# FFN weight dequantisation: negated zero points kept in fp32, loaded first, with integer weights added by an accumulating DMA; negation moved from GpSimd to ScalarE

A Trainium2 kernel in raw Bass, reviewed for correctness before it was run.

## The reference

~~~python
import numpy as np
import jax
import jax.numpy as jnp
def _softmax(x, axis=-1):
    return jax.nn.softmax(x, axis=axis)
def _gelu(x):
    return jax.nn.gelu(x, approximate=True)
def _silu(x):
    return jax.nn.silu(x)
def _sigmoid(x):
    return jax.nn.sigmoid(x)
def _layernorm(x, axis=-1, eps=1e-05):
    m = jnp.mean(x, axis=axis, keepdims=True)
    v = jnp.var(x, axis=axis, keepdims=True)
    return (x - m) / jnp.sqrt(v + eps)
def _scatter_add(tgt, idx, src, axis=0):
    return tgt.at[idx].add(src)
def _segment_sum(src, seg, n):
    return jax.ops.segment_sum(src, seg, n)
kernel_name = 'mk_xattn_ffn_d2_seqx_r8_1f17cd'
def setup_inputs(seed: int=0):
    np.random.seed(seed)
    _w = jnp.asarray
    def _rec_inputs():
        import jax
        import jax.numpy as jnp
        _rk = jax.random.key(seed)
        x = -7.109e-05 + 0.9999 * jax.random.normal(jax.random.fold_in(_rk, 1), (8, 128, 512), jnp.float32)
        _lenS = 128 - jax.random.randint(jax.random.fold_in(_rk, 7), (8,), 0, max(1, 128 // 4) + 1, jnp.int32)
        _lenS2 = 128 - jax.random.randint(jax.random.fold_in(_rk, 8), (8,), 0, max(1, 128 // 4) + 1, jnp.int32)
        _ctx_4096P = jax.random.normal(jax.random.fold_in(_rk, 11), (8, 16, 512), jnp.float32)
        _ctx_4096c = jax.random.dirichlet(jax.random.fold_in(_rk, 511), 0.3 * jnp.ones((16,), jnp.float32), (8, 128))
        _ctx_4096t = jnp.einsum('bsk,bkd->bsd', _ctx_4096c, _ctx_4096P)
        _ctx_4096t = _ctx_4096t * jax.lax.rsqrt(jnp.mean(jnp.square(_ctx_4096t)) + 1e-12) * 0.953939
        ctx_4096 = -2.6191e-05 + 0.999952 * (_ctx_4096t + 0.3 * jax.random.normal(jax.random.fold_in(_rk, 611), (8, 128, 512), jnp.float32))
        _validS = jnp.arange(128)[None, :] < _lenS[:, None]
        _validS2 = jnp.arange(128)[None, :] < _lenS2[:, None]
        _causal = jnp.tril(jnp.ones((128, 128), dtype=bool))
        mask_1x1xSxS2_ff0 = jnp.where(jnp.ones((1, 1, 128, 128), dtype=bool), 0.0, -1000000000.0).astype(jnp.float32)
        return (x, ctx_4096, mask_1x1xSxS2_ff0)
    x, ctx_4096, mask_1x1xSxS2_ff0 = _rec_inputs()
    def _L0_xattn_setup():
        import jax, jax.numpy as jnp
        import numpy as np
        TEXT_DIM = 512
        FEATURE_DIM = 512
        def _xavier_uniform(key, shape):
            fan_in, fan_out = (shape[1], shape[0])
            limit = float(np.sqrt(6.0 / (fan_in + fan_out)))
            return jax.random.uniform(key, shape, jnp.float32, -limit, limit)
        key = jax.random.key(seed)
        k1, k2, k3, k4 = jax.random.split(key, 4)
        text = jax.random.normal(k1, (8, 256, TEXT_DIM), jnp.float32)
        features = jax.random.normal(k2, (8, 72, FEATURE_DIM), jnp.float32)
        Wq = _xavier_uniform(k3, (FEATURE_DIM, TEXT_DIM))
        bq = jnp.zeros((FEATURE_DIM,), jnp.float32)
        Wk = _xavier_uniform(k4, (FEATURE_DIM, FEATURE_DIM))
        bk = jnp.zeros((FEATURE_DIM,), jnp.float32)
        return {'text': text, 'features': features, 'Wq': Wq, 'bq': bq, 'Wk': Wk, 'bk': bk}
    _L0_xattn_all = _L0_xattn_setup()
    _L0_xattn_in = {k: v for k, v in _L0_xattn_all.items() if k in ('Wq', 'bq', 'Wk', 'bk')}
    del _L0_xattn_all
    def _L0_ffn_setup():
        import jax, jax.numpy as jnp
        import numpy as np
        RANKS = (8, 16, 32, 64)
        TOPK = 1
        SCALING = 1.0 / 4
        key = jax.random.key(seed)
        ks = jax.random.split(key, 7)
        D_IN, D_OUT, MAX_R, N_RANKS = (512, 512, 64, len(RANKS))
        B_, S_ = (4, 256)
        return {'hidden_states': jax.random.normal(ks[0], (B_, S_, D_IN), jnp.float32), 'W': jax.random.normal(ks[1], (D_OUT, D_IN), jnp.float32) * 0.02, 'b': jax.random.normal(ks[2], (D_OUT,), jnp.float32) * 0.02, 'A': jax.random.normal(ks[3], (MAX_R, D_IN), jnp.float32) * 0.02, 'B': jnp.zeros((D_OUT, MAX_R), jnp.float32) + jax.random.normal(ks[4], (D_OUT, MAX_R), jnp.float32) * 0.02, 'gate_w': jax.random.normal(ks[5], (N_RANKS, D_IN), jnp.float32) * 0.02, 'gate_b': jax.random.normal(ks[6], (N_RANKS,), jnp.float32) * 0.02}
    _L0_ffn_all = _L0_ffn_setup()
    _L0_ffn_in = {k: v for k, v in _L0_ffn_all.items() if k in ('W', 'b', 'A', 'B', 'gate_w', 'gate_b')}
    del _L0_ffn_all
    def _L1_xattn_setup():
        import jax, jax.numpy as jnp
        import numpy as np
        NUM_HEADS = 32
        NUM_KV_HEADS = 8
        HEAD_DIM = 128
        HIDDEN = 512
        EPS = 1e-05
        def rmsnorm(x, w, eps=EPS):
            xf = x.astype(jnp.float32)
            var = jnp.mean(xf * xf, axis=-1, keepdims=True)
            return w * (xf * jax.lax.rsqrt(var + eps)).astype(x.dtype)
        key = jax.random.key(seed)
        ks = jax.random.split(key, 10)
        B, Q, KV = (1, 128, 6404)
        s = 1.0 / np.sqrt(HIDDEN)
        return {'hidden_states': jax.random.normal(ks[0], (B, Q, HIDDEN), jnp.float32), 'cross_attention_states': jax.random.normal(ks[1], (B, KV, HIDDEN), jnp.float32), 'attention_mask': jnp.zeros((B, 1, Q, KV), jnp.float32), 'q_proj_w': jax.random.normal(ks[2], (NUM_HEADS * HEAD_DIM, HIDDEN), jnp.float32) * s, 'k_proj_w': jax.random.normal(ks[3], (NUM_KV_HEADS * HEAD_DIM, HIDDEN), jnp.float32) * s, 'v_proj_w': jax.random.normal(ks[4], (NUM_KV_HEADS * HEAD_DIM, HIDDEN), jnp.float32) * s, 'o_proj_w': jax.random.normal(ks[5], (HIDDEN, NUM_HEADS * HEAD_DIM), jnp.float32) * s, 'q_norm_w': jnp.ones((HEAD_DIM,), jnp.float32), 'k_norm_w': jnp.ones((HEAD_DIM,), jnp.float32)}
    _L1_xattn_all = _L1_xattn_setup()
    _L1_xattn_in = {k: v for k, v in _L1_xattn_all.items() if k in ('q_proj_w', 'k_proj_w', 'v_proj_w', 'o_proj_w', 'q_norm_w', 'k_norm_w')}
    del _L1_xattn_all
    def _L1_ffn_setup():
        import jax, jax.numpy as jnp
        import numpy as np
        GROUP_SIZE = 128
        def dequantize(imatrix, scales, zeros, group_size, out_dtype):
            rs = jnp.repeat(scales, group_size, axis=0)
            rz = jnp.repeat(zeros, group_size, axis=0)
            return ((imatrix.astype(rs.dtype) - rz.astype(rs.dtype)) * rs).astype(out_dtype)
        key = jax.random.key(seed)
        ks = jax.random.split(key, 10)
        H, I, G = (512, 1792, GROUP_SIZE)
        B, S = (4, 256)
        x = jax.random.normal(ks[0], (B, S, H), dtype=jnp.float32)
        gate_w = jax.random.randint(ks[1], (H, I), 0, 16, dtype=jnp.int32)
        gate_z = jax.random.randint(ks[2], (H // G, I), 0, 16, dtype=jnp.int32)
        gate_s = jax.random.uniform(ks[3], (H // G, I), dtype=jnp.float32) * 0.01
        up_w = jax.random.randint(ks[4], (H, I), 0, 16, dtype=jnp.int32)
        up_z = jax.random.randint(ks[5], (H // G, I), 0, 16, dtype=jnp.int32)
        up_s = jax.random.uniform(ks[6], (H // G, I), dtype=jnp.float32) * 0.01
        down_w = jax.random.randint(ks[7], (I, H), 0, 16, dtype=jnp.int32)
        down_z = jax.random.randint(ks[8], (I // G, H), 0, 16, dtype=jnp.int32)
        down_s = jax.random.uniform(ks[9], (I // G, H), dtype=jnp.float32) * 0.01
        return {'x': x, 'gate_w': gate_w, 'gate_z': gate_z, 'gate_s': gate_s, 'up_w': up_w, 'up_z': up_z, 'up_s': up_s, 'down_w': down_w, 'down_z': down_z, 'down_s': down_s}
    _L1_ffn_all = _L1_ffn_setup()
    _L1_ffn_in = {k: v for k, v in _L1_ffn_all.items() if k in ('gate_w', 'gate_z', 'gate_s', 'up_w', 'up_z', 'up_s', 'down_w', 'down_z', 'down_s')}
    del _L1_ffn_all
    return {'x': x, 'ctx_4096': ctx_4096, 'mask_1x1xSxS2_ff0': mask_1x1xSxS2_ff0, 'L0_xattn_Wq': _L0_xattn_in['Wq'], 'L0_xattn_bq': _L0_xattn_in['bq'], 'L0_xattn_Wk': _L0_xattn_in['Wk'], 'L0_xattn_bk': _L0_xattn_in['bk'], 'L0_ffn_W': _L0_ffn_in['W'], 'L0_ffn_b': _L0_ffn_in['b'], 'L0_ffn_A': _L0_ffn_in['A'], 'L0_ffn_B': _L0_ffn_in['B'], 'L0_ffn_gate_w': _L0_ffn_in['gate_w'], 'L0_ffn_gate_b': _L0_ffn_in['gate_b'], 'L1_xattn_q_proj_w': _L1_xattn_in['q_proj_w'], 'L1_xattn_k_proj_w': _L1_xattn_in['k_proj_w'], 'L1_xattn_v_proj_w': _L1_xattn_in['v_proj_w'], 'L1_xattn_o_proj_w': _L1_xattn_in['o_proj_w'], 'L1_xattn_q_norm_w': _L1_xattn_in['q_norm_w'], 'L1_xattn_k_norm_w': _L1_xattn_in['k_norm_w'], 'L1_ffn_gate_w': _L1_ffn_in['gate_w'], 'L1_ffn_gate_z': _L1_ffn_in['gate_z'], 'L1_ffn_gate_s': _L1_ffn_in['gate_s'], 'L1_ffn_up_w': _L1_ffn_in['up_w'], 'L1_ffn_up_z': _L1_ffn_in['up_z'], 'L1_ffn_up_s': _L1_ffn_in['up_s'], 'L1_ffn_down_w': _L1_ffn_in['down_w'], 'L1_ffn_down_z': _L1_ffn_in['down_z'], 'L1_ffn_down_s': _L1_ffn_in['down_s']}
def reference(x, ctx_4096, mask_1x1xSxS2_ff0, L0_xattn_Wq, L0_xattn_bq, L0_xattn_Wk, L0_xattn_bk, L0_ffn_W, L0_ffn_b, L0_ffn_A, L0_ffn_B, L0_ffn_gate_w, L0_ffn_gate_b, L1_xattn_q_proj_w, L1_xattn_k_proj_w, L1_xattn_v_proj_w, L1_xattn_o_proj_w, L1_xattn_q_norm_w, L1_xattn_k_norm_w, L1_ffn_gate_w, L1_ffn_gate_z, L1_ffn_gate_s, L1_ffn_up_w, L1_ffn_up_z, L1_ffn_up_s, L1_ffn_down_w, L1_ffn_down_z, L1_ffn_down_s):
    import jax
    import jax.numpy as jnp
    def _L0_xattn_ref(text, features, Wq, bq, Wk, bk):
        import jax, jax.numpy as jnp
        import numpy as np
        TEXT_DIM = 512
        FEATURE_DIM = 512
        def _xavier_uniform(key, shape):
            fan_in, fan_out = (shape[1], shape[0])
            limit = float(np.sqrt(6.0 / (fan_in + fan_out)))
            return jax.random.uniform(key, shape, jnp.float32, -limit, limit)
        Q = jnp.einsum('btx,dx->btd', text, Wq) + bq
        K = jnp.einsum('bpx,dx->bpd', features, Wk) + bk
        scale = 1.0 / jnp.sqrt(jnp.asarray(K.shape[-1], K.dtype))
        scores = jnp.einsum('btd,bpd->btp', Q, K) * scale
        attn = jax.nn.softmax(scores, axis=-1)
        attended = jnp.einsum('btp,bpd->btd', attn, features)
        return attended
    def _L0_ffn_ref(hidden_states, W, b, A, B, gate_w, gate_b):
        import jax, jax.numpy as jnp
        import numpy as np
        RANKS = (8, 16, 32, 64)
        TOPK = 1
        SCALING = 1.0 / 4
        bsz, seq, d_in = hidden_states.shape
        out = jnp.einsum('bsd,od->bso', hidden_states, W) + b
        x = hidden_states.reshape(-1, d_in)
        scores = x @ gate_w.T + gate_b
        probs = jax.nn.softmax(scores, axis=-1)
        routing_weights, selected = jax.lax.top_k(probs, TOPK)
        routing_weights = routing_weights / jnp.sum(routing_weights, axis=-1, keepdims=True)
        lora_outputs = jnp.stack([x @ A[:r, :].T @ B[:, :r].T for r in RANKS], axis=1)
        sel = jnp.take_along_axis(lora_outputs, selected[:, :, None], axis=1)
        final = jnp.sum(sel * routing_weights[:, :, None], axis=1)
        return out + final.reshape(bsz, seq, -1)
    def _L1_xattn_ref(hidden_states, cross_attention_states, attention_mask, q_proj_w, k_proj_w, v_proj_w, o_proj_w, q_norm_w, k_norm_w):
        import jax, jax.numpy as jnp
        import numpy as np
        NUM_HEADS = 32
        NUM_KV_HEADS = 8
        HEAD_DIM = 128
        HIDDEN = 512
        EPS = 1e-05
        def rmsnorm(x, w, eps=EPS):
            xf = x.astype(jnp.float32)
            var = jnp.mean(xf * xf, axis=-1, keepdims=True)
            return w * (xf * jax.lax.rsqrt(var + eps)).astype(x.dtype)
        B, Q, _ = hidden_states.shape
        KV = cross_attention_states.shape[1]
        n_rep = NUM_HEADS // NUM_KV_HEADS
        q = (hidden_states @ q_proj_w.T).reshape(B, Q, NUM_HEADS, HEAD_DIM).transpose(0, 2, 1, 3)
        k = (cross_attention_states @ k_proj_w.T).reshape(B, KV, NUM_KV_HEADS, HEAD_DIM).transpose(0, 2, 1, 3)
        v = (cross_attention_states @ v_proj_w.T).reshape(B, KV, NUM_KV_HEADS, HEAD_DIM).transpose(0, 2, 1, 3)
        q = rmsnorm(q, q_norm_w)
        k = jnp.repeat(k, n_rep, axis=1)
        v = jnp.repeat(v, n_rep, axis=1)
        k = rmsnorm(k, k_norm_w)
        scale = 1.0 / np.sqrt(HEAD_DIM)
        scores = jnp.einsum('bhqd,bhkd->bhqk', q, k) * scale + attention_mask
        attn = jax.nn.softmax(scores.astype(jnp.float32), axis=-1).astype(q.dtype)
        out = jnp.einsum('bhqk,bhkd->bhqd', attn, v)
        out = out.transpose(0, 2, 1, 3).reshape(B, Q, NUM_HEADS * HEAD_DIM)
        return out @ o_proj_w.T
    def _L1_ffn_ref(x, gate_w, gate_z, gate_s, up_w, up_z, up_s, down_w, down_z, down_s):
        import jax, jax.numpy as jnp
        import numpy as np
        GROUP_SIZE = 128
        def dequantize(imatrix, scales, zeros, group_size, out_dtype):
            rs = jnp.repeat(scales, group_size, axis=0)
            rz = jnp.repeat(zeros, group_size, axis=0)
            return ((imatrix.astype(rs.dtype) - rz.astype(rs.dtype)) * rs).astype(out_dtype)
        dt = x.dtype
        gate_proj = dequantize(gate_w, gate_s, gate_z, GROUP_SIZE, dt)
        up_proj = dequantize(up_w, up_s, up_z, GROUP_SIZE, dt)
        down_proj = dequantize(down_w, down_s, down_z, GROUP_SIZE, dt)
        gate = jax.nn.silu(jnp.dot(x, gate_proj))
        up = jnp.dot(x, up_proj)
        return jnp.dot(gate * up, down_proj)
    x = x + _L0_xattn_ref(_layernorm(x, axis=-1), ctx_4096, L0_xattn_Wq, L0_xattn_bq, L0_xattn_Wk, L0_xattn_bk)
    x = x + _L0_ffn_ref(_layernorm(x, axis=-1), L0_ffn_W, L0_ffn_b, L0_ffn_A, L0_ffn_B, L0_ffn_gate_w, L0_ffn_gate_b)
    x = x + _L1_xattn_ref(_layernorm(x, axis=-1), ctx_4096, mask_1x1xSxS2_ff0, L1_xattn_q_proj_w, L1_xattn_k_proj_w, L1_xattn_v_proj_w, L1_xattn_o_proj_w, L1_xattn_q_norm_w, L1_xattn_k_norm_w)
    x = x + _L1_ffn_ref(_layernorm(x, axis=-1), L1_ffn_gate_w, L1_ffn_gate_z, L1_ffn_gate_s, L1_ffn_up_w, L1_ffn_up_z, L1_ffn_up_s, L1_ffn_down_w, L1_ffn_down_z, L1_ffn_down_s)
    return x
_drawn_inputs = setup_inputs
def setup_inputs(seed=0):
    import zlib
    import numpy as np
    out = dict(_drawn_inputs(seed))
    spreads = {'L0_xattn_bq': (0.0, 0.581),
     'L0_xattn_bk': (0.0, 0.8),
     'L1_xattn_q_norm_w': (1.0, 0.2),
     'L1_xattn_k_norm_w': (1.0, 0.2)}
    factors = {'L0_ffn_b': 4.759, 'L0_ffn_gate_w': 3.141, 'L0_ffn_gate_b': 8.0}
    for name, (base, spread) in spreads.items():
        noise = np.random.default_rng([zlib.crc32(name.encode()), seed]).standard_normal(out[name].shape)
        drawn = base * np.exp(spread * noise) if base else spread * noise
        out[name] = jnp.asarray(drawn.astype(out[name].dtype))
    for name, factor in factors.items():
        out[name] = (out[name] * factor).astype(out[name].dtype)
    return out
~~~

## The kernel before

This version passed the check below.

Parts that the change does not touch are left out, as marked.

~~~python
from contextlib import ExitStack
import concourse.bass as bass
from concourse import mybir
F32 = mybir.dt.float32
F32R = mybir.dt.float32r
I32 = mybir.dt.int32
ALU = mybir.AluOpType
ACT = mybir.ActivationFunctionType
AX_X = mybir.AxisListType.X
P = 128
T = 8
HALF = T // 2
D = 512
KT = D // P
TOK = T * P
NKV = 8
REP = 4
RANKS = (8, 16, 32, 64)
RMAX = RANKS[-1]
NR = len(RANKS)
F = 1792
UNITS = F // P
EPS = 1e-5
SCALE0 = 1.0 / float(D) ** 0.5
SCALE1 = 1.0 / float(P) ** 0.5
RING = 4
FIRST = 8
WQ0, WKEY, WFFN, WVAL = 12, 16, 24, 28
WGRP = 36
LEAD = 6
PLAG = 3
LATE = 10
WARM = 3
STEPS = NKV * T
DONE = T + STEPS
BODY = 2 * T
DRAIN = STEPS - 7
TURNED = STEPS - 3
def cross_attention_ffn(nc, x, ctx, ctxT, wk0, wq0, bqk, wkey, wffn, wval, agT, bTb, gate_b, norm_w, mask,
                        wqo, ffn_w, ffn_z, ffn_s, out):
    with ExitStack() as stack:
        def sb(name, shape, dt=F32):
            return stack.enter_context(nc.sbuf_tensor(name, shape, dt))
        def sem(name):
            return stack.enter_context(nc.semaphore(name))
# ... lines 46 to 76 left out
        rstd = sb("rstd", [P, T])
        ssq = sb("ssq", [P, 2, REP])
        msq = sb("msq", [P, 2, REP])
        rms = sb("rms", [P, 4, REP])
        nmax = sb("nmax", [P, T])
        rsum = sb("rsum", [P, T])
        rinv = sb("rinv", [P, T])
        sc = sb("sc", [P, T, NR])
        pmax = sb("pmax", [P, T, NR])
        ind = sb("ind", [P, T, NR - 1])
        scr = nc.dram_tensor("block_bounce", (2, KT, 32, KT, 2 * P), F32, kind="Internal").ap()
        key_scr = nc.dram_tensor("key_bounce", (4, KT, 32, KT, P), F32, kind="Internal").ap()
        norm = tb[:].rearrange("p (a n) -> p a n", a=2)
        score, sq = land[:, 0, 0:D], land[:, 0, D:2 * D]
        def raw_slot(i):
            return raw[:, i, :] if i < 2 else land[:, 1, (i - 2) * D:(i - 1) * D]
        QUART = KT * TOK
        q0T = kv[:, 0:QUART].rearrange("p (m n) -> p m n", m=KT)
        k0T = kv[:, QUART:2 * QUART].rearrange("p (m n) -> p m n", m=KT)
        ctxn = kv[:, 2 * QUART:3 * QUART].rearrange("p (b n) -> p b n", b=T)
        xnT32 = kv[:, 3 * QUART:4 * QUART].rearrange("p (m n) -> p m n", m=KT)
        zneg_scr = nc.dram_tensor("negated_zeros", (UNITS, 3 * D), I32, kind="Internal").ap()
        zero, zneg = (kv[:, 2 * QUART + k * UNITS * 3 * D // P:2 * QUART + (k + 1) * UNITS * 3 * D // P].bitcast(I32)
                      for k in range(2))
        def zeros_flat(ap):
            return ap.rearrange("u n -> (u n)").rearrange("(p c) -> p c", p=P)
        o = 2 * QUART
        hs_rows = kv[:, o:o + T * 2 * RMAX].rearrange("p (b n) -> p b n", b=T)
        hs = kv[:, o:o + T * 2 * RMAX].rearrange("p (b s n) -> p b s n", b=T, s=2)
        o += T * 2 * RMAX
        b_raw, bias_raw = kv[:, o:o + D], kv[:, o + D:o + 2 * D]
        o += 2 * D
        ag_sb = kv[:, o:o + KT * (RMAX + NR)].rearrange("p (m n) -> p m n", m=KT)
        b_twice, b_low = aoT_hi, aoT_lo
        hm_split = (probT_hi, probT_lo)
        LOWS = slice(RMAX, P)
        def hm_ones(h):
            return xnT_hi[:, h, 0:D]
        BIAS_LO = slice(RMAX + 32, P)
        def key_tile(m, e):
            pairs = kv[:, 0:2 * QUART].rearrange("p (g t b c) -> p g t b c", g=NKV // 2, t=T, b=KT)
            return pairs[:, m // T * 2 + e, m % T]
        def key_columns(pr, e, t):
            cols = kv[:, bass.ds(pr * 2 * TOK + t * 2 * P, 2 * P)]
            return cols.rearrange("p (b c) -> p b c", b=KT)[:, :, e * 32:(e + 1) * 32]
        val = kv[:, 2 * QUART:4 * QUART]
        UW = 3 * D
        GATE, UP, DOWN = (slice(k * D, (k + 1) * D) for k in range(3))
        SLOTS = 4
        def unit_raw(n):
            a = n % SLOTS * UW
            return kv[:, a:a + UW]
# ... lines 129 to 133 left out
        hidden = tb[:]
        def unit_w(par, part):
            return split[:, 1 - par, part * D:(part + 1) * D]
        def unit_h(par, part):
            a = (2 * par + part) * TOK
            return split[:, 2:4, :].rearrange("p b n -> p (b n)")[:, a:a + TOK]
        def wbuf(b, part):
            return split[:, b, part * KT * D:(part + 1) * KT * D].rearrange("p (m n) -> p m n", m=KT)
        def ctxT_half(h, part):
            return wbuf(2 + h, part)
        def ctxT_tile(t, part, k):
            return ctxT_half(t // HALF, part)[:, k, (t % HALF) * P:(t % HALF + 1) * P]
        KQ_BANK = (0, 1, 2, 3, 6, 7)
        PV_BANK = (2, 3, 0, 1)
        KEY_BANK = (6, 7, 4, 5)
        DENSE_BANK = (0, 1, 2, 3, 6, 7, 0, 1)
        WQ_BUF, WO_BUF = (1, 0), (2, 3)
        def spare(a, n):
            return split[:, 1, UW + a:UW + a + n]
        def attended(i, part):
            if i > DRAIN and i % 2 == 0:
                return spare(part * D, D)
            return (aoT_hi, aoT_lo)[part][:]
        def probs(i, part):
            if i > DRAIN + 2 and i % 2 == 0:
                return spare((2 + part) * D, D)
            return (probT_hi, probT_lo)[part][:]
        def step_values(i, part):
            if i > DRAIN + 2 and i % 2 == 0:
                return spare(4 * D + part * P, P)
# ... lines 164 to 170 left out
        def value_tile(i):
            a = i % T * NKV * P + i // T * P
            return val[:, a:a + P]
        def chunk_dst(c, part):
            if c < WQ0:
                k, h = c // 3, c % 3 - 1
# ... lines 177 to 193 left out
        p0T = (headT, prob)
        def as32(ap):
            return ap.bitcast(F32)
        def heads(ap):
            return ap.rearrange("p (h n) -> p h n", h=REP)
        def over(col, n):
# ... lines 200 to 212 left out
        LN_GROUPS = ((0, HALF), (HALF, HALF + 2), (HALF + 2, T - 1), (T - 1, T))
        def split32(ap):
            return ap.rearrange("p (h d e) -> p d h e", h=REP, d=KT)
        def turned(m):
            return (norm[:, 0], norm[:, 1], prob[:])[m % 3]
        def by_block(ap):
            return ap.rearrange("p (d h a) -> p d h a", d=KT, h=REP)
        def blocks_of(which):
            return tb[:].rearrange("p (d s h a) -> p d s h a", d=KT, s=2, h=REP)[:, :, which]
        def landed(c, which):
            return land[:, c % 2, :].rearrange("p (b s h a) -> p b s h a", b=KT, s=2, h=REP)[:, :, which]
        def by_head(ap):
            return ap.rearrange("p (h b a) -> p b h a", h=REP, b=KT)
        pair = [stack.enter_context(nc.psum_tensor(f"pair{i}", [P, 2 * D], F32)) for i in range(4)]
# ... lines 227 to 352 left out
        VALUES_AT = {-6: (11,), -5: (12,), -4: (13,), -3: (14,), -2: (15,)}
        EARLY_CHUNKS = {-5: (4, 5), -4: (6, 7), -1: (8, 9)}
        POOL_EARLY = 8
        CHUNKS_LOADED = {-5: (6, 7), -4: (8, 9)}
        FIRST_UNITS = {30: 0, 36: 1, 54: 2, 56: 3}
        ORDER = (("G", 0), ("E", 2), ("G", 1), ("E", 3), ("G", 2), ("G", 3),
                 ("U", 0), ("U", 1), ("U", 2), ("D", 0), ("D", 1), ("U", 3))
        ITEMS = len(ORDER)
        LAST = UNITS - 1
        SUM, SIDE = ITEMS - 1, ITEMS - 2
        FIRST_PAIRS = (0, None, 2, None, 1, 0, 2, 3, 1, 0, 2, 3)
        PAIRS = ((1, 0, 2, 1, 3, 0, 2, 1, 3, 0, 2, 1), (3, 0, 2, 3, 1, 0, 2, 3, 1, 0, 2, 3))
# ... lines 365 to 378 left out
        OUT_POOL = (1, 3, 5)
# ... lines 380 to 385 left out
        V_POS, A_POS = (2, 4, 5, 7, 8, SIDE), (0, 1, 3, 6, 9)
# ... lines 387 to 396 left out
        LAST_DOWN = ((0, 1, 2, 3), (0, 3, 1, 2))
        LAST_SLOT = (11, 13, 10, 12)
# ... lines 399 to 407 left out
        def _(sp):
# ... lines 409 to 411 left out
                sp.dma_start(chunk_raw(c), src).then_inc(s_first[c] if c < FIRST else s_raw[c % RING], 16)
            for k in range(KT):
                load(3 * k, wk0[k])
                for h in range(2):
                    load(3 * k + 1 + h, ctxT[k, :, h * D:(h + 1) * D])
            for h in range(2):
                tiles = slice(HALF * h, HALF * (h + 1))
                sp.dma_start(resid[:, tiles, :], x[tiles].rearrange("b p d -> p b d")).then_inc(s_x[h], 16)
                if h == 0:
                    for dst, src in ((bias, bqk), (nw, norm_w), (mask_sb, mask), (gb, gate_b.to_broadcast([P, NR])),
                                     (gds, ffn_s)):
                        sp.dma_start(dst[:], src).then_inc(s_small, 16)
                    sp.dma_start(zero, zeros_flat(ffn_z)).then_inc(s_zl, 16)
            def weights(first, end):
                for c in range(first, end):
                    w, c0 = [(w, c0) for w, c0 in ((wq0, WQ0), (wkey, WKEY), (wffn, WFFN), (wval, WVAL))
                             if c >= c0][-1]
                    load(c, w[c - c0])
            for c in range(WQ0, WFFN):
                weights(c, c + 1)
                if c == WKEY - 2:
                    sp.wait_ge(s_zn, 2)
                    sp.dma_start(zeros_flat(zneg_scr), zneg).then_inc(s_zs, 16)
                if c == WKEY - 1:
                    sp.wait_ge(s_zs, 16)
                    sp.dma_start(ctxn, ctx.rearrange("b p d -> p b d")).then_inc(s_ctxn, 16)
                if c == WFFN - 1:
                    sp.wait_ge(s_pv0, T)
                    sp.dma_start(ag_sb, agT).then_inc(s_lora, 16)
                    for half_rows in (slice(0, RMAX), LOWS):
                        sp.dma_start(b_raw[half_rows, :], bTb[0:RMAX, :]).then_inc(s_lora, 16)
                    sp.dma_start(bias_raw[LOWS, :], bTb[RMAX:RMAX + 1, :].to_broadcast([P - RMAX, D])).then_inc(s_lora, 16)
            def key_write(m):
                sp.wait_ge(s_kt, m + 1)
                if m >= 4:
                    sp.wait_ge(s_kl[m % 2], 32 * (m // 2 - 1))
                for quad in range(KT):
                    sp.dma_start(key_scr[m % 4][:, :, quad, :].rearrange("d e c -> e d c"),
                                 turned(m)[32 * quad:32 * (quad + 1), :].rearrange("e (d c) -> e d c", d=KT))\
                        .then_inc(s_kw[m % 2], 16)
            def key_read(m):
                sp.wait_ge(s_kw[m % 2], 16 * KT * (m // 2 + 1))
                for e in range(2):
# ... lines 455 to 475 left out
            def bounce_write(c):
# ... lines 477 to 483 left out
                for quad in range(KT):
                    rows = slice(32 * quad, 32 * (quad + 1))
                    sp.dma_start(scr[c % 2][:, :, quad, cols].rearrange("d e c -> e d c"),
                                 tb[rows, :].rearrange("e (d c) -> e d c", d=KT)[:, :, cols]).then_inc(s_bw, 16)
            def bounce_read(c):
                cols = bounce_columns(c)
                sp.wait_ge(s_bw, 16 * KT * (c + 1))
                if c >= 2:
                    sp.wait_ge(s_qt, min(c - 1, STEPS))
                if c >= PLAG + 2:
                    sp.wait_ge(s_ptl, c - PLAG - 1)
                sp.dma_start(land[:, c % 2, :].rearrange("p (b c) -> p b c", b=KT)[:, :, cols],
                             scr[c % 2].rearrange("d e b c -> (d e) b c")[:, :, cols]).then_inc(s_br, 16)
            def step(j):
                if j == 0:
                    group_chunk(10)
                if 0 <= j + LEAD - 1 < STEPS:
                    bounce_read(j + LEAD - 1)
                if j + LEAD < STEPS:
                    bounce_write(j + LEAD)
                if j == -LEAD:
                    group_chunk(KT)
                    group_chunk(KT + 1)
                for n in CHUNKS_LOADED.get(j, ()):
                    group_chunk(n)
                if 0 <= j < STEPS - 11:
                    group_chunk(11 + j)
            def load_unit(n):
                sp.dma_start(unit_raw(n).bitcast(I32), ffn_w[n]).then_inc(s_uw[n % SLOTS], 16)
            for j in range(-LEAD, STEPS - 2):
                step(j)
                if j in FIRST_UNITS:
                    n = FIRST_UNITS[j]
                    sp.wait_ge(s_c, BODY * -(-(n + 1) * UW // (2 * TOK)))
                    load_unit(n)
            for n in range(SLOTS, UNITS):
                sp.wait_ge(s_uu, n - SLOTS + 1)
                sp.wait_ge(s_ud, n - SLOTS + 1)
                load_unit(n)
            for t in range(T):
                if t not in OUT_POOL:
                    sp.wait_ge(s_add, DONE + t + 1 - sum(k <= t for k in OUT_POOL))
                    sp.dma_start(out[t], resid[:, t, :]).then_inc(s_out, 16)
            sp.wait_ge(s_out, 16 * T)
        @block.gpsimd
        def _(pool):
            pool.memset(ident[:], 0.0).then_inc(s_const, 1)
            pool.memset(mhalf[:], -0.5).then_inc(s_const, 1)
            pool.memset(eps[:], EPS).then_inc(s_const, 1)
            pool.memset(eps_sum[:], P * EPS).then_inc(s_const, 1)
# ... lines 534 to 537 left out
            def lo(c, n=None):
                pool.wait_ge(s_hi, (c if n is None else n) + 1)
                pool.tensor_tensor(chunk_dst(c, 1), chunk_raw(c), as32(chunk_dst(c, 0)),
                                   ALU.subtract).then_inc(s_lo, 1)
            def ln_rstd(k, h):
                n = 2 * k + h
                first, end = LN_GROUPS[h] if k == 3 else (HALF * h, HALF * (h + 1))
                cols, size = slice(first, end), end - first
                pool.wait_ge(s_ag, T * k + end)
                pool.tensor_tensor(veps[:, cols], mv[:, cols, 1], eps[:, 0:size], ALU.add).then_inc(s_ve, 1)
                pool.wait_ge(s_ve, n + 1)
                pool.tensor_tensor(rstd[:, cols], veps[:, cols], mhalf[:, 0:size], ALU.pow).then_inc(s_rstd, 1)
            def rms_of(par, n, s_in, s_mid, s_done):
                pool.wait_ge(s_in, n)
                pool.tensor_tensor(msq[:, par, :], ssq[:, par, :], eps[:, 0:REP], ALU.add).then_inc(s_mid, 1)
                pool.wait_ge(s_mid, n)
                pool.tensor_tensor(rms[:, (n - 1) % 4, :], msq[:, par, :], mhalf[:, 0:REP], ALU.pow).then_inc(s_done, 1)
            for k in range(KT):
                lo(3 * k)
            ln_rstd(0, 0)
            for c in range(WQ0, WQ0 + 2):
                lo(c)
            ln_rstd(0, 1)
            pool.wait_ge(s_zl, 16)
            pool.tensor_tensor(zneg, zero, zero, ALU.subtract).then_inc(s_zn, 1)
            pool.wait_ge(s_zn, 1)
            pool.tensor_tensor(zneg, zneg, zero, ALU.subtract).then_inc(s_zn, 1)
            for c in range(WQ0 + 2, WFFN):
                lo(c)
            for m in range(2 * T):
                rms_of(m % 2, m + 1, s_ks, s_km, s_kr)
                if m in (1, 3):
                    ln_rstd(1, m // 2)
                if m == 5:
                    pool.wait_ge(s_bh, 1)
                    pool.tensor_tensor(b_low[0:RMAX, :], b_raw[0:RMAX, :], as32(b_twice[0:RMAX, :]), ALU.subtract)\
                        .then_inc(s_bl, 1)
                if T + 1 <= m < T + 1 + KT:
                    lo(WFFN + m - (T + 1))
            for c in range(WVAL, WVAL + 2 * KT):
                lo(c)
            for h in range(2):
                ln_rstd(2, h)
            for c in range(WGRP, WGRP + KT):
                lo(c)
            def zeros_off(n):
                if n == 0:
                    pool.wait_ge(s_zs, 16)
                pool.wait_ge(s_uw[n % SLOTS], 16 * (n // SLOTS + 1))
                pool.dma_start(unit_raw(n).bitcast(I32), zneg_scr[n:n + 1, :].to_broadcast([P, UW]), accum_op=ALU.add)\
                    .then_inc(s_uz[n % SLOTS], 16)
            def hidden_lo(i, p):
                n, par = unit_at(p, i), i % 2
                pool.wait_ge(s_hh, n + 1)
                pool.tensor_tensor(unit_h(par, 1), hidden, as32(unit_h(par, 0)), ALU.subtract).then_inc(s_hl, 1)
            def add_down(i, p, c):
                n = unit_at(p, i)
                pool.wait_ge(s_ta, by_scalar(n + 1, 9) if c == 0 else by_scalar(n + 2, 1 if c == 2 else 3))
                tmp, done = {0: (tmp_a, s_pa), 2: (tmp_c, s_p2), 3: (tmp_b, s_pb)}[c]
                pool.tensor_tensor(accT[:, c, :], accT[:, c, :], tmp, ALU.add).then_inc(done, 1)
            def unit(i, p):
                hidden_lo(i - 1, p)
                if i >= 3:
                    add_down(i - 2, p, 2)
                    add_down(i - 2, p, 3)
                if i + 2 < UNITS:
                    zeros_off(i + 2)
                if p is not None or i >= 2:
                    add_down(i - 1, p, 0)
            def weight_lo(n, p):
                pool.wait_ge(s_wh, at(p, n) - KT + 1)
                pool.tensor_tensor(chunk_dst(WGRP + n, 1), raw[:, n % 2, :], as32(chunk_dst(WGRP + n, 0)),
                                   ALU.subtract).then_inc(s_lo, 1)
            def step(j, p):
                def valid(k):
# ... lines 613 to 618 left out
                if valid(j + LEAD - 1):
                    i = j + LEAD - 1
                    n = at(p, i)
                    pool.wait_ge(s_sq, n + 1)
                    pool.tensor_tensor(msq[:, i % 2, :], ssq[:, i % 2, :], eps_sum[:], ALU.add).then_inc(s_ms, 1)
                    pool.wait_ge(s_ms, n + 1)
                    if p is not None or i >= 4:
# ... lines 626 to 631 left out
                if valid(j + 2):
# ... lines 633 to 635 left out
                    pool.tensor_tensor(vcur_lo[:], val[:, bass.ds(g * P + (i % T) * NKV * P, P)], as32(vcur_hi[:]),
                                       ALU.subtract).then_inc(s_vl, 1)
                if valid(j + 2):
                    i = j + 2
                    pool.wait_ge(s_pt, at(p, i) + 1)
                    pool.tensor_tensor(by_head(probT_lo[:]), landed(i + PLAG, 1), as32(by_head(probT_hi[:])),
                                       ALU.subtract).then_inc(s_ptl, 1)
            for j in range(-LEAD, DRAIN + 1):
                step(j, None)
# ... lines 645 to 649 left out
            def values_lo(i):
                pool.wait_ge(s_vh, i + 1)
                pool.tensor_tensor(step_values(i, 1), value_tile(i), as32(step_values(i, 0)),
                                   ALU.subtract).then_inc(s_vl, 1)
            probs_normed(TURNED)
            pool.wait_ge(s_sq, STEPS)
            pool.tensor_tensor(msq[:, 1, :], ssq[:, 1, :], eps_sum[:], ALU.add).then_inc(s_ms, 1)
            pool.wait_ge(s_ms, STEPS)
            pool.wait_ge(s_sm, STEPS - 4)
# ... lines 659 to 662 left out
            pool.tensor_tensor(by_head(probs(STEPS - 4, 1)), landed(STEPS - 4 + PLAG, 1),
                               as32(by_head(probs(STEPS - 4, 0))), ALU.subtract).then_inc(s_ptl, 1)
            values_lo(STEPS - 3)
            zeros_off(2)
# ... lines 667 to 672 left out
            for e, (dst, tmp, h) in enumerate((dst, tmp, h) for h in range(2)
                                              for dst, tmp in ((gated(0), tmp_a), (upped, tmp_b))):
                pool.wait_ge(s_ta, 2 * e + 2)
                pool.tensor_tensor(dst[:, half(h)], dst[:, half(h)], tmp[:, half(h)], ALU.add).then_inc(s_fa, 1)
            for i in range(1, UNITS):
                unit(i, None)
# ... lines 679 to 684 left out
            pool.wait_ge(s_ta, by_scalar(LAST, 9) + 1)
            pool.tensor_tensor(accT[:, 1, :], accT[:, 1, :], tmp_c, ALU.add).then_inc(s_p1, 1)
            pool.wait_ge(s_ta, by_scalar(LAST, 9) + 2)
            pool.tensor_tensor(accT[:, 3, :], accT[:, 3, :], tmp_b, ALU.add).then_inc(s_pb, 1)
            for e, (h, c) in enumerate(((1, 0), (1, 3))):
                last_added(e, h, c)
            for e, t in enumerate(OUT_POOL):
                pool.wait_ge(s_oc, e + 1)
                pool.tensor_tensor(resid[:, t, :], resid[:, t, :], out_tmp(e), ALU.add).then_inc(s_po, 1)
        @block.scalar
        def _(act):
            def hi(c):
# ... lines 697 to 699 left out
                else:
                    act.wait_ge(s_raw[c % RING], 16 * (turn + 1))
                act.activation(chunk_dst(c, 0), chunk_raw(c), ACT.Copy).then_inc(s_hi, 1)
            def ln_hi(k, t, keep=False):
                n = T * k + t
                act.wait_ge(s_xt, n + 1)
                src = ln_bank(k, t)[:].rearrange("p (m n) -> p m n", m=KT)
                if keep:
                    act.activation(xnT32[:, :, tile(t)], src, ACT.Copy)
                act.activation(xnT_hi[:, :, tile(t)], src, ACT.Copy).then_inc(s_xhi, 1)
            for c in range(WQ0):
                hi(c)
            act.wait_ge(s_small, 80)
            for n in range(4 * KT):
                m, h = kq_item(n)
                is_q = n // (2 * KT)
                act.wait_ge(s_kq, n + 1)
                dst = (k0T, q0T)[is_q]
                act.activation(dst[:, m, h * D:(h + 1) * D], bank[KQ_BANK[n % 6]][:], ACT.Identity,
                               bias=bias[:, KT * (1 - is_q) + m:KT * (1 - is_q) + m + 1]).then_inc(s_kqe, 1)
                if 2 <= n < 2 + KT:
                    hi(WQ0 + n - 2)
                for t in {6: range(HALF), 8: (4, 5), 9: (6, 7)}.get(n, ()):
                    ln_hi(0, t)
                if 2 * KT <= n < 3 * KT:
                    hi(WKEY + n - 2 * KT)
            for c in range(WKEY + KT, WFFN):
                hi(c)
            p0 = norm[:].rearrange("p a n -> p (a n)")
            for b in range(T):
                act.wait_ge(s_nm0, b // HALF + 1)
                act.activation(p0[:, tile(b)], bank[4 + b // HALF][:, tile(b % HALF)], ACT.Exp,
                               bias=nmax[:, b:b + 1], scale=SCALE0, accum_out=rsum[:, b:b + 1]).then_inc(s_ex0, 1)
            for h in range(2):
                act.wait_ge(s_pt0, HALF * (h + 1))
                act.activation(p0T[h][:], bank[h][:], ACT.Copy).then_inc(s_pe0, 1)
            def squares(src, par, s_done):
                for h in range(REP):
                    done = act.activation(sq[:, tile(h)], src[:, tile(h)], ACT.Square, scale=float(P) ** -0.5,
                                          accum_out=ssq[:, par, h:h + 1])
                done.then_inc(s_done, 1)
            for m in range(2 * T):
                act.wait_ge(s_ka, m + 1)
                if m >= 2:
# ... lines 744 to 747 left out
                if m == 4:
                    act.wait_ge(s_lora, 64)
                    act.activation(b_twice[:], b_raw, ACT.Copy).then_inc(s_bh, 1)
                if m == 5:
                    act.activation(b_low[LOWS, :], bias_raw[LOWS, :], ACT.Copy).then_inc(s_bh, 1)
                if 7 <= m < 7 + T:
                    ln_hi(1, m - 7, keep=True)
# ... lines 755 to 760 left out
            for h in range(2):
                act.wait_ge(s_ht, HALF * (h + 1))
                act.activation(hm_split[h][:], bank[4 + h][:], ACT.Copy).then_inc(s_he, 1)
            for h in range(2):
                act.activation(hm_ones(h)[0:RMAX, :], bank[4 + h][0:RMAX, :], ACT.Copy).then_inc(s_hc, 1)
            act.wait_ge(s_w, T)
            for c in range(WVAL + KT, WGRP):
                hi(c)
            def copy_values(m):
                act.wait_ge(s_v, m + 1)
                vb, t = divmod(m, T)
                act.activation(val[:, t * NKV * P + vb * D:t * NKV * P + (vb + 1) * D], bank[6 + m % 2][:],
                               ACT.Copy).then_inc(s_ve1, 1)
            for m in range(T + 3):
                copy_values(m)
# ... lines 776 to 779 left out
            def weight_hi(n, p):
# ... lines 781 to 787 left out
                if k == KT and (p is not None or n >= 4 * KT):
                    act.wait_ge(s_f, at(p, n) - KT - T)
                act.activation(chunk_dst(WGRP + n, 0), raw[:, n % 2, :], ACT.Copy).then_inc(s_wh, 1)
            def step_attended(j):
                act.wait_ge(s_e, j + 1)
                if j >= 1:
                    act.wait_ge(s_f, j)
                act.activation(aoT_hi[:], bank[6][:], ACT.Copy).then_inc(s_ah, 1)
            def step_values_hi(i):
                if i >= 1:
                    act.wait_ge(s_e, i)
                act.activation(vcur_hi[:], value_tile(i), ACT.Copy).then_inc(s_vh, 1)
            def step_probs_hi(i):
                act.wait_ge(s_br, 16 * (i + PLAG + 1))
                if i >= 1:
                    act.wait_ge(s_e, i)
                act.activation(by_head(probT_hi[:]), landed(i + PLAG, 1), ACT.Copy).then_inc(s_pt, 1)
            def step(j, p):
                def valid(k):
# ... lines 807 to 834 left out
                if valid(j + LEAD - 1):
                    i = j + LEAD - 1
                    act.wait_ge(s_br, 16 * (at(p, i) + 1))
                    if p is not None or i >= 1:
                        act.wait_ge(s_c, at(p, i))
                    if i == 0 and p is None:
                        act.wait_ge(s_wqk, 1)
                    act.activation(by_head(headT[:]), landed(i, 0), ACT.Copy, scale=wqk[:, 0:1]).then_inc(s_qt, 1)
                if valid(j + 2) and j not in (-1, 0):
                    step_values_hi(j + 2)
                if valid(j + 2) and j != -1:
                    step_probs_hi(j + 2)
                if valid(j + 4):
                    i = j + 4
                    act.wait_ge(s_mx, at(p, i) + 1)
                    if p is not None or i >= 1:
                        act.wait_ge(s_tp, at(p, i))
                    for h in range(REP):
                        done = act.activation(prob[:, tile(h)], bank[2 + i % 2][:, tile(h)], ACT.Exp,
                                              bias=nmax[:, h:h + 1], accum_out=rsum[:, h:h + 1])
                    done.then_inc(s_ex, 1)
            def ready(i, p, cols, part, done):
                act.activation(unit_w(i % 2, part), unit_raw(i)[:, cols].bitcast(I32), ACT.Copy).then_inc(done, 1)
            def gate_ready(i, p):
                act.wait_ge(s_uz[i % SLOTS], 16 * (i // SLOTS + 1))
                if i < 2 and p is None:
                    act.wait_ge(s_a, STEPS - T * (1 - i))
                else:
                    act.wait_ge(s_it, 4 * KT if p is None and i == 2 else item(unit_at(p, i) - 2, 5))
                ready(i, p, GATE, 0, s_ug)
            def up_ready(i, p):
                if p is not None or i >= 2:
                    act.wait_ge(s_it, 4 * KT if p is None and i == 2 else item(unit_at(p, i) - 2, SUM))
                ready(i, p, UP, 1, s_uu)
            def down_ready(i, p):
                if p is not None or i >= 2:
                    act.wait_ge(s_it, item(unit_at(p, i), 3))
                ready(i, p, DOWN, 2, s_ud)
            for j in range(-LEAD, DRAIN):
                step(j, None)
                if j == STEPS - 9:
                    gate_ready(0, None)
                if j == STEPS - 8:
                    up_ready(0, None)
            def attended_hi(i):
                act.wait_ge(s_e, i + 1)
                if i != DRAIN + 1:
                    act.wait_ge(s_f, i if i == DRAIN else i - 1)
                act.activation(attended(i, 0), attend_bank(i), ACT.Copy).then_inc(s_ah, 1)
            def query_squares(i):
                act.wait_ge(s_tq, i + 1)
# ... lines 886 to 891 left out
            def query_heads(i):
                act.wait_ge(s_br, 16 * (i + 1))
                act.wait_ge(s_c, i)
                act.activation(by_head(headT[:]), landed(i, 0), ACT.Copy, scale=wqk[:, 0:1]).then_inc(s_qt, 1)
            def values_hi(i):
                if i != TURNED - 1:
                    act.wait_ge(s_e, i if i < TURNED else i - 1)
                act.activation(step_values(i, 0), value_tile(i), ACT.Copy).then_inc(s_vh, 1)
            def probs_hi(i):
                if i < TURNED:
                    act.wait_ge(s_br, 16 * (i + PLAG + 1))
                    act.activation(by_head(probs(i, 0)), landed(i + PLAG, 1), ACT.Copy).then_inc(s_pt, 1)
                else:
                    act.wait_ge(s_pp, i - TURNED + 1)
                    act.activation(probs(i, 0), turn_bank(i), ACT.Copy).then_inc(s_pt, 1)
            def exps(i):
                act.wait_ge(s_mx, i + 1)
# ... lines 909 to 953 left out
            def first(h, which):
# ... lines 955 to 957 left out
                for k in range(2):
                    act.wait_ge(s_it, 2 * KT * h + KT * which + k + 1)
                    act.activation((dst, tmp)[k][:, half(h)], bank[src[k]][:], ACT.Copy,
                                   scale=gu_s[:, 0, KT * which + k:KT * which + k + 1]).then_inc(s_ta, 1)
            def silu(i, p, cols=slice(0, TOK)):
                act.activation(gated(i % 2)[:, cols], gated(i % 2)[:, cols], ACT.Silu).then_inc(s_si, 1)
            def take(i, p, pos, dst, scale):
                act.wait_ge(s_it, item(unit_at(p, i), pos))
                act.activation(dst, pair[pair_of(i, p, pos)][:], ACT.Copy, scale=scale).then_inc(s_ta, 1)
            def hidden_hi(i, p):
                n, par = unit_at(p, i), i % 2
                act.wait_ge(s_hm, n + 2)
                act.activation(unit_h(par, 0), hidden, ACT.Copy).then_inc(s_hh, 1)
            def unit(i, p):
                n, par = unit_at(p, i), i % 2
# ... lines 973 to 1026 left out
            def last_hi(h):
                act.wait_ge(s_hm, UNITS + 1 + h)
                act.activation(unit_h(LAST % 2, 0)[:, half(h)], last_sum_bank(h), ACT.Copy).then_inc(s_hh, 1)
            take(LAST, None, 9, tmp_a, down_s[:, 1 - LAST % 2, 0:1])
            act.wait_ge(s_p2, LAST - 2)
# ... lines 1032 to 1035 left out
            act.wait_ge(s_it, item(LAST, 13))
            act.activation(tmp_b, pair[pair_of(LAST, None, 13)][:], ACT.Copy, scale=down_s[:, 1 - LAST % 2, 3:4]).then_inc(s_ta, 1)
            act.wait_ge(s_ds, UNITS)
            for e, (h, c) in enumerate(((1, 0), (1, 3))):
                act.wait_ge(s_it, item(LAST, 13) + KT * h + LAST_DOWN[h].index(c) + 1)
# ... lines 1041 to 1044 left out
                act.activation((tmp_a if c == 0 else tmp_c)[:, half(h)], bank[last_bank(c, h)][:], ACT.Copy,
                               scale=down_s[:, LAST % 2, c:c + 1]).then_inc(s_ta, 1)
            for e, t in enumerate(OUT_POOL):
                act.wait_ge(s_ot, t + 1)
                act.activation(out_tmp(e), bank[out_bank(t)][:], ACT.Copy).then_inc(s_oc, 1)
            for e, t in enumerate(OUT_POOL):
                act.wait_ge(s_po, e + 1)
                act.dma_start(out[t], resid[:, t, :]).then_inc(s_out, 16)
        @block.vector
        def _(dve):
# ... lines 1055 to 1065 left out
            def ln_norm(k, t):
# ... lines 1067 to 1073 left out
                dve.tensor_scalar(ln_buf(k, t), resid[:, t, :], mv[:, t, 0:1], rstd[:, t:t + 1],
                                  ALU.subtract, ALU.mult).then_inc(s_xn, 1)
            def ln_lo(k, t):
                n = T * k + t
                dve.wait_ge(s_xhi, n + 1)
                dve.tensor_tensor(xnT_lo[:, :, tile(t)], ln_bank(k, t)[:].rearrange("p (m n) -> p m n", m=KT),
                                  as32(xnT_hi[:, :, tile(t)]), ALU.subtract).then_inc(s_xlo, 1)
            def ctx_lo(c):
                dve.wait_ge(s_hi, c + 1)
# ... lines 1083 to 1104 left out
            for h in range(2):
                cols = slice(HALF * h, HALF * (h + 1))
                dve.wait_ge(s_sc0, HALF * (h + 1))
                dve.tensor_reduce(rinv[:, cols], heads(bank[4 + h][:]), AX_X, ALU.max).then_inc(s_mx0, 1)
                dve.wait_ge(s_mx0, h + 1)
                dve.tensor_scalar(nmax[:, cols], rinv[:, cols], -SCALE0, None, ALU.mult).then_inc(s_nm0, 1)
            dve.wait_ge(s_nm0, 2)
            for h in range(2):
                cols = slice(HALF * h, HALF * (h + 1))
                dve.wait_ge(s_ex0, HALF * (h + 1))
                dve.reciprocal(rinv[:, cols], rsum[:, cols]).then_inc(s_ri0, 1)
            def key_norm(n):
                dve.wait_ge(s_kr, n + 1)
# ... lines 1118 to 1126 left out
            for b in range(T):
# ... lines 1128 to 1133 left out
                dve.scalar_tensor_tensor(out=resid[:, b, :], in0=bank[PV_BANK[b % 4]][:], scalar=rinv[:, b:b + 1],
                                         in1=resid[:, b, :], op0=ALU.mult, op1=ALU.add).then_inc(s_at0, 1)
            for m in range(2, 2 * T + 1):
                if m == 2:
# ... lines 1138 to 1820 left out
def _program(nc, shapes):
    args = {n: nc.dram_tensor(f"in_{n}_dram", s, d, kind="ExternalInput").ap() for n, s, d in shapes}
    args["out"] = nc.dram_tensor("out_0_dram", (T, P, D), F32, kind="ExternalOutput").ap()
# ... lines 1824 to 1869 left out
~~~

## The change

The change moves zero-point subtraction into fp32. ScalarE negates the zero points once with a scaled Copy, and SP stores them to a DRAM scratch. Each unit's SBUF slot is then filled with the broadcast negated zeros, and a GpSimd DMA adds the int32 weights with a cast on the way. This removes two integer subtractions from GpSimd, and the later ScalarE copies read ready fp32 differences.

~~~diff
--- before.py
+++ after.py
@@ -94,11 +94,12 @@
         q0T = kv[:, 0:QUART].rearrange("p (m n) -> p m n", m=KT)
         k0T = kv[:, QUART:2 * QUART].rearrange("p (m n) -> p m n", m=KT)
         ctxn = kv[:, 2 * QUART:3 * QUART].rearrange("p (b n) -> p b n", b=T)
         xnT32 = kv[:, 3 * QUART:4 * QUART].rearrange("p (m n) -> p m n", m=KT)
-        zneg_scr = nc.dram_tensor("negated_zeros", (UNITS, 3 * D), I32, kind="Internal").ap()
-        zero, zneg = (kv[:, 2 * QUART + k * UNITS * 3 * D // P:2 * QUART + (k + 1) * UNITS * 3 * D // P].bitcast(I32)
+        zneg_scr = nc.dram_tensor("negated_zeros", (UNITS, 3 * D), F32, kind="Internal").ap()
+        zero, zneg = (kv[:, 2 * QUART + k * UNITS * 3 * D // P:2 * QUART + (k + 1) * UNITS * 3 * D // P]
                       for k in range(2))
+        zero = zero.bitcast(I32)
         def zeros_flat(ap):
             return ap.rearrange("u n -> (u n)").rearrange("(p c) -> p c", p=P)
         o = 2 * QUART
         hs_rows = kv[:, o:o + T * 2 * RMAX].rearrange("p (b n) -> p b n", b=T)
@@ -429,9 +430,9 @@
                     load(c, w[c - c0])
             for c in range(WQ0, WFFN):
                 weights(c, c + 1)
                 if c == WKEY - 2:
-                    sp.wait_ge(s_zn, 2)
+                    sp.wait_ge(s_zn, 1)
                     sp.dma_start(zeros_flat(zneg_scr), zneg).then_inc(s_zs, 16)
                 if c == WKEY - 1:
                     sp.wait_ge(s_zs, 16)
                     sp.dma_start(ctxn, ctx.rearrange("b p d -> p b d")).then_inc(s_ctxn, 16)
@@ -508,9 +509,9 @@
                     group_chunk(n)
                 if 0 <= j < STEPS - 11:
                     group_chunk(11 + j)
             def load_unit(n):
-                sp.dma_start(unit_raw(n).bitcast(I32), ffn_w[n]).then_inc(s_uw[n % SLOTS], 16)
+                sp.dma_start(unit_raw(n), zneg_scr[n:n + 1, :].to_broadcast([P, UW])).then_inc(s_uw[n % SLOTS], 16)
             for j in range(-LEAD, STEPS - 2):
                 step(j)
                 if j in FIRST_UNITS:
                     n = FIRST_UNITS[j]
@@ -557,12 +558,8 @@
             ln_rstd(0, 0)
             for c in range(WQ0, WQ0 + 2):
                 lo(c)
             ln_rstd(0, 1)
-            pool.wait_ge(s_zl, 16)
-            pool.tensor_tensor(zneg, zero, zero, ALU.subtract).then_inc(s_zn, 1)
-            pool.wait_ge(s_zn, 1)
-            pool.tensor_tensor(zneg, zneg, zero, ALU.subtract).then_inc(s_zn, 1)
             for c in range(WQ0 + 2, WFFN):
                 lo(c)
             for m in range(2 * T):
                 rms_of(m % 2, m + 1, s_ks, s_km, s_kr)
@@ -580,12 +577,10 @@
                 ln_rstd(2, h)
             for c in range(WGRP, WGRP + KT):
                 lo(c)
             def zeros_off(n):
-                if n == 0:
-                    pool.wait_ge(s_zs, 16)
                 pool.wait_ge(s_uw[n % SLOTS], 16 * (n // SLOTS + 1))
-                pool.dma_start(unit_raw(n).bitcast(I32), zneg_scr[n:n + 1, :].to_broadcast([P, UW]), accum_op=ALU.add)\
+                pool.dma_start(unit_raw(n), ffn_w[n], accum_op=ALU.add)\
                     .then_inc(s_uz[n % SLOTS], 16)
             def hidden_lo(i, p):
                 n, par = unit_at(p, i), i % 2
                 pool.wait_ge(s_hh, n + 1)
@@ -718,8 +713,11 @@
                 act.activation(dst[:, m, h * D:(h + 1) * D], bank[KQ_BANK[n % 6]][:], ACT.Identity,
                                bias=bias[:, KT * (1 - is_q) + m:KT * (1 - is_q) + m + 1]).then_inc(s_kqe, 1)
                 if 2 <= n < 2 + KT:
                     hi(WQ0 + n - 2)
+                if n == 2 + KT:
+                    act.wait_ge(s_zl, 16)
+                    act.activation(zneg, zero, ACT.Copy, scale=-1.0).then_inc(s_zn, 1)
                 for t in {6: range(HALF), 8: (4, 5), 9: (6, 7)}.get(n, ()):
                     ln_hi(0, t)
                 if 2 * KT <= n < 3 * KT:
                     hi(WKEY + n - 2 * KT)
@@ -853,9 +851,9 @@
                         done = act.activation(prob[:, tile(h)], bank[2 + i % 2][:, tile(h)], ACT.Exp,
                                               bias=nmax[:, h:h + 1], accum_out=rsum[:, h:h + 1])
                     done.then_inc(s_ex, 1)
             def ready(i, p, cols, part, done):
-                act.activation(unit_w(i % 2, part), unit_raw(i)[:, cols].bitcast(I32), ACT.Copy).then_inc(done, 1)
+                act.activation(unit_w(i % 2, part), unit_raw(i)[:, cols], ACT.Copy).then_inc(done, 1)
             def gate_ready(i, p):
                 act.wait_ge(s_uz[i % SLOTS], 16 * (i // SLOTS + 1))
                 if i < 2 and p is None:
                     act.wait_ge(s_a, STEPS - T * (1 - i))
~~~

## The check

The check is the build for the chip, then a run in the instruction-level simulator with its race detector on. The run must end, and the outputs must be finite and agree with the reference within bounds. The ways it can end:

A. it passes
B. a data race: two accesses to the same memory (SBUF, PSUM or DRAM) that nothing orders, a PSUM bank conflict among them
C. a semaphore race: a wait that different increments can meet, or an increment or clear that is not ordered with a wait and can change what the wait sees
D. deadlock or hang: instructions wait on each other for ever, whether the build finds the cycle, the simulator stops, or the run times out
E. NaN or inf turns up in an output or on the way
F. wrong values: finite, but they differ from the reference by more than the check allows
G. a read of memory that was never written or still holds another tile's data, or an access out of bounds
H. the build refuses the kernel: no space, an operand or instruction that the hardware rules do not allow, or a check of the builder such as low-precision accumulation
I. the chip stops the program with an error

## The review, before the run

**Zero and zneg buffers.** Each takes 14·1536/128 = 168 columns of `kv` from `2 * QUART`. SP loads `zero` (`s_zl` 16), ScalarE waits for 16, writes `zneg` and raises `s_zn` to 1, and SP waits for 1. The `ctxn` load that overwrites both follows `sp.wait_ge(s_zs, 16)`. There is no race, and the counts match.

**zneg_scr.** The reader is now SP in `load_unit`. SP itself passed `s_zs >= 16` much earlier, so dropping the pool's wait is safe.

**Unit slots.** SP fills a slot and raises `s_uw`. The pool waits `16 * (n // SLOTS + 1)` and then accumulates. `gate_ready` waits on `s_uz`. Reuse is still guarded by `s_uu` and `s_ud`. All of this is unchanged and sound.

**Numerics.** The values are integers from -15 to 15, exact in fp32. `-z + w` equals `w - z`.

**Legality.** The pool DMA now casts int32 to fp32 and accumulates in one transfer. The Trainium skill's page on DMA allows each of these from GpSimd only, which is where it is issued. It does not say that the two may be combined, so a builder refusal is possible. `ACT.Copy` with a scale and ScalarE reads of int32 both appear in the passing version.

**Engine order around the negation.** This place deserves the least trust. SP runs `for c in range(WQ0, WFFN)`, loading chunk c and then acting on c. With `WKEY = 16`, the branch `c == WKEY - 2` is c = 14. SP loads chunk 14 and then blocks at `sp.wait_ge(s_zn, 1)`. Chunk 15 is loaded only on the next trip, after that wait. The earlier loop over `KT` covers only chunks 0 to 11, and no other code loads 15.

The only increment of `s_zn` is now on ScalarE, at `if n == 2 + KT`, which is n = 6. Before reaching it, ScalarE runs `hi(WQ0 + n - 2)` for n = 2, 3, 4, 5, which is chunks 12, 13, 14 and 15.

At n = 5, `hi(15)` executes `act.wait_ge(s_raw[c % RING], 16 * (turn + 1))`. Slot 3 of the ring is filled by chunk 11 and then by chunk 15. Chunks below `FIRST = 8` use `s_first`, so the wait is for 32 and chunk 11 supplies only 16. The other 16 come from chunk 15's load.

The cycle closes. ScalarE at n = 5 waits for chunk 15. SP at c = 14 waits for `s_zn`. `s_zn` comes from ScalarE at n = 6. ScalarE's queue is in order, so the negation cannot pass `hi(15)`.

The old code avoided this. The pool did the negation after `lo(12)` and `lo(13)` and before `lo(14)`, so it needed nothing that SP issues after c = 14. Placing the ScalarE negation before `hi(15)`, for example at n = 4 after `hi(14)`, would break the cycle.

The K projections that feed `s_kq` for n up to 5 need only chunks 0 to 11, so ScalarE does reach `hi(15)`. Everything downstream then starves.

Chances: A 2%, B 2%, C 1%, D 81%, E 1%, F 2%, G 1%, H 9%, I 1%.

Forecast: D

## The result

The version deadlocked.

~~~text
DeadlockException: Deadlock detected!
simulate(): machine quiescent with 33 timeline(s) still parked — deadlock:
  core 0 I-1172: parked on SemWait { wait: SyncWait { sync_type: semaphore, id: 119, ant_name: Some("chunk_hi"), wait_mode: sem_ge_imm, wait_value: Some(16), wait_reg: None }, receive_overhead_ns: 35 }
  core 0 I-1174: parked on DeviceAcquire { device: Engine { engine: Pool, component: WAIT_STAGE }, role: OTHER, parts: DeviceParts { mask: 65535, mode: 0 } }
  core 0 I-1176: parked on DeviceAcquire { device: Engine { engine: Pool, component: WAIT_STAGE }, role: OTHER, parts: DeviceParts { mask: 65535, mode: 0 } }
  core 0 I-1178: parked on DeviceAcquire { device: Engine { engine: Pool, component: WAIT_STAGE }, role: OTHER, parts: DeviceParts { mask: 65535, mode: 0 } }
  core 0 I-1180: parked on DeviceAcquire { device: Engine { engine: Pool, component: WAIT_STAGE }, role: OTHER, parts: DeviceParts { mask: 65535, mode: 0 } }
  core 0 I-1182: parked on DeviceAcquire { device: Engine { engine: Pool, component: WAIT_STAGE }, role: OTHER, parts: DeviceParts { mask: 65535, mode: 0 } }
  core 0 I-1184: parked on DeviceAcquire { device: Engine { engine: Pool, component: WAIT_STAGE }, role: OTHER, parts: DeviceParts { mask: 65535, mode: 0 } }
  core 0 I-1186: parked on DeviceAcquire { device: Engine { engine: Pool, component: WAIT_STAGE }, role: OTHER, parts: DeviceParts { mask: 65535, mode: 0 } }
  core 0 I-1188: parked on DeviceAcquire { device: Engine { engine: Pool, component: WAIT_STAGE }, role: OTHER, parts: DeviceParts { mask: 65535, mode: 0 } }
  core 0 I-1196: parked on DeviceAcquire { device: Engine { engine: Pool, component: ISSUE_QUEUE }, role: OTHER, parts: DeviceParts { mask: 65535, mode: 0 } }
  core 0 I-2315: parked on SemWait { wait: SyncWait { sync_type: semaphore, id: 111, ant_name: Some("raw_loaded3"), wait_mode: sem_ge_imm, wait_value: Some(32), wait_reg: None }, receive_overhead_ns: 8 }
  core 0 I-2317: parked on DeviceAcquire { device: Engine { engine: Activation, component: WAIT_STAGE }, role: OTHER, parts: DeviceParts { mask: 65535, mode: 0 } }
  core 0 I-2319: parked on DeviceAcquire { device: Engine { engine: Activation, component: WAIT_STAGE }, role: OTHER, parts: DeviceParts { mask: 65535, mode: 0 } }
  core 0 I-2321: parked on DeviceAcquire { device: Engine { engine: Activation, component: WAIT_STAGE }, role: OTHER, parts: DeviceParts { mask: 65535, mode: 0 } }
  core 0 I-2323: parked on DeviceAcquire { device: Engine { engine: Activation, component: W
~~~

## The repair

A later version passed the same check. Against the failing version:

~~~diff
--- before.py
+++ after.py
@@ -708,19 +708,19 @@
             for n in range(4 * KT):
                 m, h = kq_item(n)
                 is_q = n // (2 * KT)
                 act.wait_ge(s_kq, n + 1)
                 dst = (k0T, q0T)[is_q]
                 act.activation(dst[:, m, h * D:(h + 1) * D], bank[KQ_BANK[n % 6]][:], ACT.Identity,
                                bias=bias[:, KT * (1 - is_q) + m:KT * (1 - is_q) + m + 1]).then_inc(s_kqe, 1)
                 if 2 <= n < 2 + KT:
                     hi(WQ0 + n - 2)
-                if n == 2 + KT:
+                if n == 2:
                     act.wait_ge(s_zl, 16)
                     act.activation(zneg, zero, ACT.Copy, scale=-1.0).then_inc(s_zn, 1)
                 for t in {6: range(HALF), 8: (4, 5), 9: (6, 7)}.get(n, ()):
                     ln_hi(0, t)
                 if 2 * KT <= n < 3 * KT:
                     hi(WKEY + n - 2 * KT)
             for c in range(WKEY + KT, WFFN):
                 hi(c)
             p0 = norm[:].rearrange("p a n -> p (a n)")
~~~

## Why

**The lines.** Moving the negation into ScalarE's stream at `if n == 2 + KT:` causes the hang. There it stands behind a wait that needs SP to run on, while SP is held until the negation is done.

**Code order on SP.** The loop is `for c in range(WQ0, WFFN)`, that is c = 12 to 23. Each trip first runs `weights(c, c + 1)` and then the extra branches.
- c = 12 and 13: SP loads chunks 12 and 13.
- c = 14, which is `WKEY - 2`: SP loads chunk 14, then stops at `sp.wait_ge(s_zn, 1)`.
- c = 15: SP would load chunk 15, but only after that wait.

**Code order on ScalarE.** In the `n` loop, `hi(WQ0 + n - 2)` runs for n = 2, 3, 4 and 5, which are chunks 12, 13, 14 and 15. The negation that raises `s_zn` comes at n = 6, after `hi(15)`.

**The cycle.** ScalarE at `hi(15)` waits for chunk 15 to land. SP has not issued that load, because it stands earlier at c = 14 and waits for `s_zn`. The only remaining increment of `s_zn` is ScalarE's, one trip after `hi(15)`. Neither can move.

**The tool's message.** Chunk 15 uses ring slot 15 % 4 = 3. Chunk 11 is the first load counted there, since chunks below `FIRST = 8` use `s_first`, and chunk 15 is the second. The parked Activation wait is on `raw_loaded3` with value 32, the count after two loads.

The Pool wait on `chunk_hi` with value 16 fits `pool.wait_ge(s_hi, (c if n is None else n) + 1)` for `lo(15)`. The Pool engine had passed `lo(14)`, so `hi(14)` was done and chunk 14 had landed. That places SP after the load of chunk 14. The Pool engine is a bystander, and the `WAIT_STAGE` and `ISSUE_QUEUE` entries fit instructions queued behind the blocked waits.

**Why the earlier version ran.** There the Pool engine did the negation after `lo(12)` and `lo(13)` and before `lo(14)`. It needed no load that SP issues after c = 14.

**The repair.** One line changes: `if n == 2 + KT:` becomes `if n == 2:`. In trip n = 2, ScalarE runs `hi(12)`, waits for `s_zl`, negates, and raises `s_zn`. All of this stands before `hi(13)`. The `zero` load behind `s_zl` is issued by SP before the weight loop. `s_zn` therefore depends on nothing that SP issues after its own wait.

This cures the fault, because the cycle is gone and every wait keeps its count. The fp32 scratch, the swapped order of fill and accumulate, and `ready` without its bitcast are untouched by the repair, and the repaired version passed with them. They have nothing to do with the hang.

**Not settled.** The printed part of the message holds no SP entry, so SP's wait on `s_zn` follows from the code and from the repair, not from a tool line. The first lines of `load` and the count `turn` in `hi` are left out above.

## On a chip

Yes: the chip would hang too, since the engines would wait on each other's semaphores with no one left to raise them. This rests on the kernel's code and on the Trainium skill's page on debugging hangs, which lists an unsatisfiable set of semaphore waits as a cause. No chip run is shown.

## The review in hindsight

The review was right. The deciding step was to list each engine's program in order with real chunk numbers: SP stops at c = 14 before loading chunk 15, and ScalarE needs chunk 15 at n = 5, one trip before the negation at n = 6. It also worked out the wait value 32 on ring slot 3, which the tool then printed.

Its suggested place, n = 4 after `hi(14)`, breaks the same cycle by the printed code but was not run. The repair uses n = 2.

Its 9% for a builder refusal rested on the DMA that casts and accumulates at once. The repaired version keeps that DMA and passed, so that doubt is closed.

## What to carry to other kernels

When work moves from one engine's stream to another, the semaphore counts can still match while the order no longer does. For the new increment, list every wait that stands before it in its new queue, and check that none of them needs something the waiting engine issues after its own wait. A load loop with a wait between two loads deserves this check with actual loop numbers, because every later load depends on that wait.
